# A change to a kernel

A Trainium2 kernel in raw Bass. Each change is traced through the code before it is run; then its result is given, and at the end why.

## The inputs

From the reference program:

~~~python
kernel_name = 'mk_cond_resid_d4_seqx_r8_5b4a4c'
~~~

The reference program's inputs, by name, type and shape:

~~~text
x: float32 [8, 128, 512]
itok_B_0_15: int32 [8]
itok_B_0_7: int32 [8]
itok_B_0_4: int32 [8]
itok_B_2_6: int32 [8]
L0_cond_weight: float32 [16, 512, 512]
L1_cond_W: float32 [512, 512]
L1_cond_Wr: float32 [8, 512]
L1_cond_A: float32 [8, 16, 512]
L1_cond_B: float32 [8, 512, 16]
L2_cond_weight: float32 [512, 512]
L2_cond_bias: float32 [512]
L2_cond_lora_A: float32 [5, 512, 32]
L2_cond_lora_B: float32 [512, 32]
L3_cond_W_gate: float32 [1376, 512]
L3_cond_W_up: float32 [1376, 512]
L3_cond_W_down: float32 [512, 1376]
L3_cond_A_gate: float32 [1, 16, 16, 512]
L3_cond_B_gate: float32 [1, 16, 1376, 16]
L3_cond_A_up: float32 [1, 16, 16, 512]
L3_cond_B_up: float32 [1, 16, 1376, 16]
L3_cond_A_down: float32 [1, 16, 16, 1376]
L3_cond_B_down: float32 [1, 16, 512, 16]
~~~

## The kernel

This version passes the check below. Parts that the changes do not touch are left out, as marked.

~~~python
from contextlib import ExitStack
import concourse.bass as bass
from concourse import mybir
F32 = mybir.dt.float32
F32R = mybir.dt.float32r
I32 = mybir.dt.int32
U32 = mybir.dt.uint32
ALU = mybir.AluOpType
ACT = mybir.ActivationFunctionType
AX_X = mybir.AxisListType.X
P = 128
B, S, D = 8, 128, 512
C = D // P
T = B * S
H = 2
HB = B // H
HT = T // H
E, R = 8, 16
ER = E * R
TM1 = ER + E
R2 = 32
RG = 2 * R
FC = 11
LANG_BIAS = 5.0
SCALING1 = 2.0
SCALING = 0.5
BANK = 512
KC = C - 1
WARM_UP = 9
W0_RING = 3
def bass_four_residual_layers(nc, xT, ids0, ids1, ids2, ids3, w0, w1, aw1, b1, w2, a2, b2, bias2,
                              wgu, agu, sel, bgu, wd, ad, bd, out):
    ctx = ExitStack()
    with ctx:
        base = (nc.sbuf_base + 31) // 32 * 32
        def at(name, off, shape, dt=F32):
            return nc.alloc_sbuf_tensor_at(name, [P, *shape], dt, offset=base + off)
        KB = 1024
        o_xf, o_xb, o_act = 0, 16 * KB, 48 * KB
        o_xa = o_act
        o_w0 = o_act + 32 * KB
        o_w1 = o_act + 56 * KB
        o_w2 = o_act + 72 * KB
        o_wgu = 136 * KB
# ... lines 45 to 49 left out
        o_misc = o_ad + 11 * KB
        x_f = at("x_f", o_xf, [C, T])
        xa = at("xa", o_xa, [2, C, T], F32R)
        xb = at("xb", o_xb, [2, C, T], F32R)
# ... lines 54 to 80 left out
        act_hl = at("act_hl", o_act, [FC, 2, T], F32R)
# ... lines 82 to 84 left out
        td_st = at("td_st", o_slot2 + 4 * KB, [T], F32R)
        td_uv = [at(f"td_uv{i}", o_slot2 + 2 * i * KB, [HT], F32R) for i in range(H)]
        bd_raw = at("bd_raw", o_raw, [B // 2, D])
        bd_st = at("bd_st", o_bst, [B // 2, D], F32R)
        m = [o_misc]
        def own(name, shape, dt=F32):
            n = 4
            for k in shape:
                n *= k
            t = at(name, m[0], shape, dt)
            m[0] += (n + 31) // 32 * 32
            return t
# ... lines 97 to 100 left out
        wd_hl = [own("wd_hl0", [2, FC, P], F32R), at("wd_hl1", o_xb, [2, FC, P], F32R),
                 at("wd_hl2", o_xb + 11 * KB, [2, FC, P], F32R), at("wd_hl3", o_wgu, [2, FC, P], F32R)]
# ... lines 103 to 122 left out
        bank = [ctx.enter_context(nc.psum_tensor(f"bank{i}", [P, BANK], F32)) for i in range(8)]
        def sem(name):
            return ctx.enter_context(nc.semaphore(name))
# ... lines 126 to 136 left out
        out_sent = sem("out_sent")
# ... lines 138 to 146 left out
        td_tm, td_done, down_done = sem("td_tm"), sem("td_done"), sem("down_done")
# ... lines 148 to 160 left out
        wgu_lo, bgu_ready, act_mul, act_lo = sem("wgu_lo"), sem("bgu_ready"), sem("act_mul"), sem("act_lo")
        ad_lo, down_lo, td_lo, x3_sum = sem("ad_lo"), sem("down_lo"), sem("td_lo"), sem("x3_sum")
        def w0_landed(b):
            return 16 * (b // W0_RING + (b % W0_RING > 0))
        def number(l, h, o):
            return 8 * (l - 1) + C * h + o
        def thin1_bank(h, j):
            return bank[4 + j if h == 0 else j]
        splits = ["aw1"] + [f"w1_{o}" for o in range(C)] + ["b1", "a2"] + [f"w2_{o}" for o in range(C)] + ["b2", "agu"]
        nth = {name: i + 1 for i, name in enumerate(splits)}
        def split_views(name):
            if name == "aw1":
                return aw1_raw[:], aw1_hl[:, :, 0], aw1_hl[:, :, 1]
            if name == "b1":
                return b1_raw[:], b1_hl[:, 0], b1_hl[:, 1]
            if name == "a2":
                return a2_raw[:], a2_hl[:, :, :, 0], a2_hl[:, :, :, 1]
            if name == "agu":
                return agu_raw[:], agu_hl[:, :, :, 0], agu_hl[:, :, :, 1]
            if name == "b2":
                return b2_raw[:], b2_st[:], None
            raw, hl = (w1_raw, w1_hl) if name[1] == "1" else (w2_raw, w2_hl)
            o = int(name[3:])
            return raw[:, o], hl[:, 0, o], hl[:, 1, o]
        split_source = {"aw1": (aw1_in, 16), "b1": (b1_in, 16), "a2": (a2_in, 16 * B), "agu": (agu_in, 16 * B),
                        "b2": (b2_in, 16)}
# ... lines 187 to 190 left out
        def t3_block(h, g, par):
            rows = slice(64 * par, 64 * par + 64)
            dst = t3_st[rows, g, h * HT:(h + 1) * HT].rearrange("p (q b s) -> p q b s", b=2, s=S)
            src = bank[2 + g][rows].rearrange("p (q b s) -> p q b s", b=2, s=S)
            return dst[:, :, par], src[:, :, par]
        down_splits = {
            "wd_0": (wd_in[0], 16, wd_raw[0], wd_hl[0]), "wd_1": (wd_in[1], 16, wd_raw[1], wd_hl[1]),
            "bd": (bd_in, 16 * B, bd_raw, bd_st),
            "wd_2": (wd_in[2], 16, wd_raw[2], wd_hl[2]), "wd_3": (wd_in[3], 16, wd_raw[3], wd_hl[3])}
        down_nth = {name: i + 1 for i, name in enumerate(down_splits)}
        def td_block(h, par):
            rows = slice(64 * par, 64 * par + 64)
            dst = td_st[rows, h * HT:(h + 1) * HT].rearrange("p (q b s) -> p q b s", b=2, s=S)
            src = bank[2 + h][rows].rearrange("p (q b s) -> p q b s", b=2, s=S)
            return dst[:, :, par], src[:, :, par]
        block = ctx.enter_context(nc.Block())
        @block.sync
        def _(sp):
            def id_of(src, b, last):
                return sp.value_load(src[0:1, b:b + 1], min_val=0, max_val=last)
            adapter = id_of(ids0, 0, w0.shape[0] - 1)
            for c in range(C):
                sp.dma_start(w0_raw[0][:, c], w0[adapter][:, c * D:(c + 1) * D]).then_inc(w0c_in[c], 16)
            for b in range(1, B):
                adapter = id_of(ids0, b, w0.shape[0] - 1)
                if b >= 2:
                    sp.dma_start(x_f[:, :, b * S:(b + 1) * S], xT[b]).then_inc(x_in[b], 16)
                if b == W0_RING:
                    sp.wait_ge(l0_tm, 1)
                if b > W0_RING:
                    sp.wait_ge(w0_raw_used, b - W0_RING)
                    sp.wait_ge(w0_lo, KC * (b - W0_RING))
                for k, (first, end) in enumerate(((0, 2), (2, 3), (3, 4))):
                    sp.dma_start(w0_raw[b % W0_RING][:, first:end],
                                 w0[adapter][:, first * D:end * D]).then_inc(w0_in[b % W0_RING][k], 16)
                if b == 2:
                    sp.dma_start(aw1_raw[:], aw1).then_inc(aw1_in, 16)
                    sp.dma_start(lang_i[:], ids1.partition_broadcast(P)).then_inc(lang_in, 16)
            for o in range(C):
                sp.dma_start(w1_raw[:, o], w1[:, o]).then_inc(w1_in[o], 16)
            sp.dma_start(b1_raw[:], b1).then_inc(b1_in, 16)
            sp.wait_ge(w0_raw_used, 6)
            sp.wait_ge(w0_lo, KC * 6)
            sp.dma_start(w2_raw[:], w2).then_inc(w2_in, 16)
            for b in range(B):
                sp.dma_start(a2_raw[:, b], a2[id_of(ids2, b, a2.shape[0] - 1)]).then_inc(a2_in, 16)
            sp.dma_start(b2_raw[:], b2).then_inc(b2_in, 16)
            sp.dma_start(bias_sb[:], bias2).then_inc(bias_in, 16)
            sp.dma_start(sel_raw[:], sel).then_inc(sel_in, 16)
            adapter3 = [id_of(ids3, b, agu.shape[0] - 1) for b in range(B)]
            sp.wait_ge(l0_tm, 8)
            for b in range(B):
                sp.dma_start(agu_raw[:, b], agu[adapter3[b]]).then_inc(agu_in, 16)
            def load_gate_up(fc, slot):
                sp.dma_start(wgu_raw[slot][:], wgu[fc]).then_inc(wgu_in[slot], 16)
                for b in range(B):
                    rows = slice(64 * (b % 2), 64 * (b % 2) + 64)
                    sp.dma_start(bgu_raw[slot][rows, b // 2], bgu[adapter3[b], fc]).then_inc(bgu_in[slot], 16)
            sp.wait_ge(w12_lo, nth["w2_3"])
# ... lines 250 to 258 left out
            sp.wait_ge(bgu_ready, FC - 2)
            load_gate_up(FC - 1, 0)
            for b in range(B):
                sp.dma_start(ad_raw[:, b], ad[adapter3[b]]).then_inc(ad_in, 16)
            sp.dma_start(wd_raw[0][:], wd[0]).then_inc(wd_in[0], 16)
            sp.wait_ge(wgu_lo, FC)
            sp.wait_ge(bgu_ready, FC)
            sp.dma_start(wd_raw[1][:], wd[1]).then_inc(wd_in[1], 16)
            for b in range(B):
                rows = slice(64 * (b % 2), 64 * (b % 2) + 64)
                sp.dma_start(bd_raw[rows, b // 2], bd[adapter3[b]]).then_inc(bd_in, 16)
            sp.wait_ge(down_lo, down_nth["wd_0"])
            sp.dma_start(wd_raw[2][:], wd[2]).then_inc(wd_in[2], 16)
            sp.wait_ge(up_done, 2 * FC)
            sp.dma_start(wd_raw[3][:], wd[3]).then_inc(wd_in[3], 16)
            for h in range(H):
                for o in range(C):
                    sp.wait_ge(x3_sum, C * h + o + 1)
                    cols = slice(h * HT, (h + 1) * HT)
                    sp.dma_start(out[o, :, cols], x_f[:, o, cols]).then_inc(out_sent, 16)
            sp.wait_ge(out_sent, 16 * H * C)
        @block.gpsimd
        def _(pool):
            pool.memset(ident[:], 0.0).then_inc(const_step, 1)
            pool.wait_ge(const_step, 1)
            pool.affine_select(out=ident[:], in_=ident[:], compare_op=ALU.not_equal, fill=1.0, base=0,
                               pattern=[[-1, P]], channel_multiplier=1).then_inc(ident_ready, 1)
            pool.iota(iota_e[:], [[1, E]], base=0, channel_multiplier=0,
                      allow_small_or_imprecise_dtypes=True).then_inc(iota_ready, 1)
            for b in range(1, B):
                cols = slice(b * S, (b + 1) * S)
                pool.wait_ge(x_in[b], 16)
                pool.tensor_copy(xa[:, 0, 1:C, cols], x_f[:, 1:C, cols]).then_inc(x0_hi, 1)
                pool.wait_ge(x0_hi, b)
                pool.tensor_tensor(xa[:, 1, 1:C, cols], x_f[:, 1:C, cols],
                                   xa[:, 0, 1:C, cols].bitcast(F32), ALU.subtract).then_inc(x0_lo, 1)
            pool.wait_ge(l0_tr, B)
            pool.wait_ge(w12_lo, nth["a2"])
            pool.memset(t3_st[:].bitcast(F32), 0.0).then_inc(t3_zeroed, 1)
            pool.wait_ge(sel_copied, 1)
            pool.wait_ge(hi_lo_copied, 1)
            pool.memset(td_st[:].bitcast(F32), 0.0).then_inc(td_zeroed, 1)
        @block.scalar
        def _(act):
            def high(dst, src):
                return act.activation(dst, src, ACT.Copy)
            def split_hi(name):
                s, n = split_source[name]
                act.wait_ge(s, n)
                raw, hi, _ = split_views(name)
                high(hi, raw).then_inc(w12_hi, 1)
            def copy_y0(b):
                act.wait_ge(l0_tm, b + 1)
                if b >= 2:
                    act.wait_ge(l0_tr, b - 1)
                act.activation(y0[b % 2][:], bank[b % 2][:], ACT.Copy).then_inc(y0_copied, 1)
            def x1_high(b):
                cols = slice(b * S, (b + 1) * S)
                act.wait_ge(x1_sum, b + 1)
                high(xb[:, 0, :, cols], x_f[:, :, cols]).then_inc(x1_hi, 1)
            for b in range(2):
                act.dma_start(x_f[:, :, b * S:(b + 1) * S], xT[b]).then_inc(x_in[b], 16)
            for b in range(1, B):
                if b > W0_RING:
                    act.wait_ge(l0_tm, b - W0_RING + 1)
                if b == 3:
                    split_hi("aw1")
                for k in range(KC):
                    if k == KC - 1:
                        copy_y0(b - 1)
                    act.wait_ge(w0_in[b % W0_RING][k], w0_landed(b))
                    high(w0_hl[b % W0_RING][:, 0, k], w0_raw[b % W0_RING][:, 1 + k]).then_inc(w0_hi, 1)
                if b == 7:
                    split_hi("w1_0")
                    split_hi("w1_1")
                if b >= 2:
                    x1_high(b - 2)
            split_hi("w1_2")
            copy_y0(7)
            x1_high(6)
            split_hi("w1_3")
            split_hi("b1")
            def router_exp(h):
                act.wait_ge(gap_ready, h + 1)
                act.activation(gap_e[:], gap[:], ACT.Exp).then_inc(gap_exp, 1)
            def hg_high(h):
                act.wait_ge(l1_tr, h + 1)
                high(hg_hl[:, 0, h * HT:(h + 1) * HT], bank[0][:]).then_inc(hg_hi, 1)
            def x_high(l, h, o):
                n = number(l, h, o)
                dst = (xa if l == 1 else xb)[:, 0, o, h * HT:(h + 1) * HT]
                act.wait_ge(x_sum, n + 1)
                high(dst, x_f[:, o, h * HT:(h + 1) * HT]).then_inc(x_hi, 1)
            router_exp(0)
            x1_high(7)
# ... lines 354 to 363 left out
            def t2_uv_high(h):
                act.wait_ge(l2_tm, h + 1)
                high(uv[0:2 * R2, h * HT:(h + 1) * HT], bank[h][0:2 * R2]).then_inc(t2_uv_hi, 1)
            def t2_high(h):
                act.wait_ge(t2_done, h + 1)
                high(t2_st[:, h * HT:(h + 1) * HT], bank[2 + h][:]).then_inc(t2_hi, 1)
            def gate_up_hi(fc, slot, uses, free):
                act.wait_ge(wgu_in[slot], 16 * uses)
                if free is not None:
                    act.wait_ge(up_done, free)
                high(wgu_hl[slot][:, 0], wgu_raw[slot][:]).then_inc(wgu_hi, 1)
                act.wait_ge(bgu_in[slot], 16 * B * uses)
                high(bgu_st[slot][:], bgu_raw[slot][:]).then_inc(bgu_hi, 1)
# ... lines 377 to 389 left out
            def t3_uv_high(h):
                act.wait_ge(l3_tm, h + 1)
                high(uv[0:2 * RG, h * HT:(h + 1) * HT], bank[h][0:2 * RG]).then_inc(t3_uv_hi, 1)
            def t3_high(h):
                act.wait_ge(t3_done, h + 1)
                act.wait_ge(t3_zeroed, 1)
                for g, par in T3_BLOCKS:
                    dst, src = t3_block(h, g, par)
                    high(dst, src).then_inc(t3_hi, 1)
            def silu_and_high(fc, h):
                n = 2 * fc + h
                act.wait_ge(gate_done, n + 1)
                act.activation(act_f[h][:], bank[4 + 2 * h][:], ACT.Silu).then_inc(silu_done, 1)
                act.wait_ge(act_mul, n + 1)
                high(act_hl[:, fc, 0, h * HT:(h + 1) * HT], act_f[h][:]).then_inc(act_hi, 1)
            def down_split_hi(name):
                s, n, raw, hl = down_splits[name]
                act.wait_ge(s, n)
                high(hl[:] if name == "bd" else hl[:, 0], raw[:]).then_inc(down_hi, 1)
            def td_uv_high(h):
                act.wait_ge(td_tm, h + 1)
                high(td_uv[h][0:2 * R], bank[h][0:2 * R]).then_inc(td_uv_hi, 1)
            def td_high(h):
                act.wait_ge(td_done, h + 1)
                act.wait_ge(td_zeroed, 1)
                for par in range(2):
                    dst, src = td_block(h, par)
                    high(dst, src).then_inc(td_hi, 1)
            t3_uv_high(0)
            t3_high(0)
# ... lines 420 to 452 left out
        def _(dve):
            def low(dst, src, hi):
                return dve.tensor_tensor(dst, src, hi.bitcast(F32), ALU.subtract)
            def split_lo(name):
                raw, hi, lo = split_views(name)
                dve.wait_ge(w12_hi, nth[name])
                if name == "b2":
                    low(hi[64:P], raw[64:P], hi[64:P]).then_inc(w12_lo, 1)
                else:
                    low(lo, raw, hi).then_inc(w12_lo, 1)
            def x1_add(b):
                cols = slice(b * S, (b + 1) * S)
                dve.wait_ge(l0_tr, b + 1)
                dve.tensor_tensor(x_f[:, :, cols], bank[2 + b % 2][:].rearrange("p (c t) -> p c t", c=C),
                                  x_f[:, :, cols], ALU.add).then_inc(x1_sum, 1)
            def x1_low(b):
                cols = slice(b * S, (b + 1) * S)
                dve.wait_ge(x1_hi, b + 1)
                low(xb[:, 1, :, cols], x_f[:, :, cols], xb[:, 0, :, cols]).then_inc(x1_lo, 1)
            def sum_ranks1(h, j):
                dve.wait_ge(l1_tm, HB * h + j + 1)
                dve.tensor_reduce(h_sum[h][:, j], thin1_bank(h, j)[:, 0:2 * TM1].rearrange(
                    "p (k n) -> p n k", k=2), AX_X, ALU.add).then_inc(ranks_summed, 1)
            steps = [0]
            def step(ins):
                steps[0] += 1
                ins.then_inc(router_step, 1)
                dve.wait_ge(router_step, steps[0])
            def bias_of_language():
                dve.wait_ge(lang_in, 16)
                dve.wait_ge(iota_ready, 1)
                step(dve.tensor_copy(lang_f[:], lang_i[:]))
                step(dve.tensor_tensor(lang_bias[:], iota_e[:].unsqueeze(1).to_broadcast([P, B, E]),
                                       lang_f[:].unsqueeze(2).to_broadcast([P, B, E]), ALU.is_equal))
                step(dve.tensor_scalar(lang_bias[:], lang_bias[:], LANG_BIAS, None, ALU.mult))
            for q in range(4):
                last = dve.memset(lo_rows16[32 * q:32 * q + 32], -1.0 * (q % 2))
            last.then_inc(masks_ready, 1)
            for b in range(1, B):
                if b == 3:
                    split_lo("aw1")
                for k in range(KC):
                    dve.wait_ge(w0_hi, KC * (b - 1) + k + 1)
                    low(w0_hl[b % W0_RING][:, 1, k], w0_raw[b % W0_RING][:, 1 + k],
                        w0_hl[b % W0_RING][:, 0, k]).then_inc(w0_lo, 1)
                if b == 7:
                    split_lo("w1_0")
                    split_lo("w1_1")
                x1_add(b - 1)
                if b >= 2:
                    x1_low(b - 2)
                if b == 4:
                    bias_of_language()
                if b >= 5:
                    sum_ranks1(0, b - 5)
            split_lo("w1_2")
            sum_ranks1(0, 3)
            def router(h):
                bcast = [P, HB, E]
                if h == 1:
                    for j in range(HB):
                        sum_ranks1(1, j)
                dve.wait_ge(ranks_summed, HB * h + HB)
                step(dve.tensor_tensor(logits[:], h_sum[h][:, :, ER:TM1], lang_bias[:, HB * h:HB * h + HB], ALU.add))
                for j in range(HB):
                    ins = dve.max(top_v[:, j], logits[:, j])
                step(ins)
                if h == 1:
                    dve.wait_ge(gap_exp, 1)
                dve.tensor_tensor(gap[:], top_v[:, :, 1], top_v[:, :, 0], ALU.subtract).then_inc(gap_ready, 1)
                for j in range(HB):
                    ins = dve.max_index(top_i[:, j], top_v[:, j], logits[:, j])
                step(ins)
                step(dve.tensor_copy(top_f[:], top_i[:, :, 0:2]))
                for k in range(2):
                    dve.tensor_tensor(eq[:, k], iota_e[:].unsqueeze(1).to_broadcast(bcast),
                                      top_f[:, :, k:k + 1].to_broadcast(bcast), ALU.is_equal)
                dve.wait_ge(gap_exp, h + 1)
                step(dve.tensor_scalar(gate_w[:, 0], gap_e[:], 1.0, None, ALU.add))
                step(dve.reciprocal(gate_w[:, 1], gate_w[:, 0]))
                step(dve.tensor_scalar(gate_w[:, 2], gate_w[:, 1], SCALING1, None, ALU.mult))
                step(dve.tensor_tensor(gate_w[:, 3], gate_w[:, 2], gap_e[:], ALU.mult))
                for k in range(2):
                    ins = dve.tensor_tensor(eq[:, k], eq[:, k],
                                            gate_w[:, 2 + k].unsqueeze(2).to_broadcast(bcast), ALU.mult)
                step(ins)
                step(dve.tensor_tensor(logits[:], eq[:, 0], eq[:, 1], ALU.add))
                dve.tensor_tensor(h_gated[h][:].rearrange("p j (e r) -> p j e r", e=E),
                                  h_sum[h][:, :, 0:ER].rearrange("p j (e r) -> p j e r", e=E),
                                  logits[:].unsqueeze(3).to_broadcast([P, HB, E, R]),
                                  ALU.mult).then_inc(h_gated_ready, 1)
            def hg_low(h):
                cols = slice(h * HT, (h + 1) * HT)
                dve.wait_ge(hg_hi, h + 1)
                low(hg_hl[:, 1, cols], bank[0][:], hg_hl[:, 0, cols]).then_inc(hg_lo, 1)
            def x_add(l, h, o):
                n = number(l, h, o)
                dst = x_f[:, o, h * HT:(h + 1) * HT]
                dve.wait_ge(main_done, n + 1)
                if l == 1:
                    ins = dve.tensor_tensor(dst, bank[4 + n % 4][:], dst, ALU.add)
                else:
                    ins = dve.scalar_tensor_tensor(out=dst, in0=bank[4 + n % 4][:], scalar=bias_sb[:, o:o + 1],
                                                   in1=dst, op0=ALU.add, op1=ALU.add)
                ins.then_inc(x_sum, 1)
            def x_low(l, h, o):
                cols = slice(h * HT, (h + 1) * HT)
                xs = xa if l == 1 else xb
                dve.wait_ge(x_hi, number(l, h, o) + 1)
                low(xs[:, 1, o, cols], x_f[:, o, cols], xs[:, 0, o, cols]).then_inc(x_lo, 1)
            router(0)
            split_lo("w1_3")
# ... lines 565 to 570 left out
            def residual(l, h, between):
                for o in range(C + 1):
                    if o < C:
                        x_add(l, h, o)
                    if o > 0:
                        x_low(l, h, o - 1)
                        if between:
                            split_lo(between.pop(0))
# ... lines 579 to 585 left out
            def t2_uv_low(h):
                cols = slice(h * HT, (h + 1) * HT)
                dve.wait_ge(t2_uv_hi, h + 1)
                low(uv[2 * R2:4 * R2, cols], bank[h][0:2 * R2], uv[0:2 * R2, cols]).then_inc(t2_uv_lo, 1)
            def t2_low(h):
                cols = slice(h * HT, (h + 1) * HT)
                dve.wait_ge(masks_ready, 1)
                dve.wait_ge(t2_hi, h + 1)
                dve.scalar_tensor_tensor(out=t2_st[:, cols], in0=t2_st[:, cols].bitcast(F32),
                                         scalar=lo_rows16[:, 0:1], in1=bank[2 + h][:], op0=ALU.mult,
                                         op1=ALU.add).then_inc(t2_lo, 1)
            def gate_up_lo(fc, slot, n):
                dve.wait_ge(wgu_hi, n)
                low(wgu_hl[slot][:, 1], wgu_raw[slot][:], wgu_hl[slot][:, 0]).then_inc(wgu_lo, 1)
                dve.wait_ge(bgu_hi, n)
                dve.scalar_tensor_tensor(out=bgu_st[slot][:], in0=bgu_st[slot][:].bitcast(F32),
                                         scalar=lo_rows16[:, 0:1], in1=bgu_raw[slot][:],
                                         op0=ALU.mult, op1=ALU.add).then_inc(bgu_ready, 1)
            t2_uv_low(0)
            dve.wait_ge(sel_in, 16)
# ... lines 606 to 614 left out
            def t3_uv_low(h):
                cols = slice(h * HT, (h + 1) * HT)
                dve.wait_ge(t3_uv_hi, h + 1)
                low(uv[2 * RG:4 * RG, cols], bank[h][0:2 * RG], uv[0:2 * RG, cols]).then_inc(t3_uv_lo, 1)
            def t3_low(h):
                if h == 0:
                    dve.wait_ge(hi_lo_copied, 1)
                for i, (g, par) in enumerate(T3_BLOCKS):
                    dst, src = t3_block(h, g, par)
                    dve.wait_ge(t3_hi, 4 * h + i + 1)
                    dve.scalar_tensor_tensor(out=dst, in0=dst.bitcast(F32),
                                             scalar=hi_lo[64 * par:64 * par + 64, 0:1],
                                             in1=src, op0=ALU.mult, op1=ALU.add).then_inc(t3_lo, 1)
            def mul_and_low(fc, h):
                n = 2 * fc + h
                cols = slice(h * HT, (h + 1) * HT)
                dve.wait_ge(silu_done, n + 1)
                dve.wait_ge(up_done, n + 1)
                dve.tensor_tensor(act_f[h][:], bank[5 + 2 * h][:], act_f[h][:], ALU.mult).then_inc(act_mul, 1)
                dve.wait_ge(act_hi, n + 1)
                low(act_hl[:, fc, 1, cols], act_f[h][:], act_hl[:, fc, 0, cols]).then_inc(act_lo, 1)
            def down_split_lo(name):
                _, _, raw, hl = down_splits[name]
                dve.wait_ge(down_hi, down_nth[name])
                if name == "bd":
                    dve.scalar_tensor_tensor(out=hl[:], in0=hl[:].bitcast(F32), scalar=lo_rows16[:, 0:1],
                                             in1=raw[:], op0=ALU.mult, op1=ALU.add).then_inc(down_lo, 1)
                else:
                    low(hl[:, 1], raw[:], hl[:, 0]).then_inc(down_lo, 1)
            def td_uv_low(h):
                dve.wait_ge(td_uv_hi, h + 1)
                low(td_uv[h][2 * R:4 * R], bank[h][0:2 * R], td_uv[h][0:2 * R]).then_inc(td_uv_lo, 1)
            def td_low(h):
                dve.wait_ge(td_hi, 2 * h + 2)
                for par in range(2):
                    dst, src = td_block(h, par)
                    dve.scalar_tensor_tensor(out=dst, in0=dst.bitcast(F32), scalar=hi_lo[64 * par:64 * par + 64, 0:1],
                                             in1=src, op0=ALU.mult, op1=ALU.add).then_inc(td_lo, 1)
            def x3_add(h, o):
                dst = x_f[:, o, h * HT:(h + 1) * HT]
                dve.wait_ge(down_done, C * h + o + 1)
                dve.tensor_tensor(dst, bank[4 + o][:], dst, ALU.add).then_inc(x3_sum, 1)
            t3_uv_low(0)
            t3_low(0)
            t3_uv_low(1)
            mul_and_low(0, 0)
            t3_low(1)
            mul_and_low(0, 1)
            with dve.Fori(0, 4) as i:
                for u in range(2):
                    fc = 2 * i + 1 + u
                    gate_up_lo(fc + 1, u, fc + 2)
                    for h in range(H):
                        mul_and_low(fc, h)
            dve.wait_ge(ad_hi, 1)
            low(ad_hl[:, :, :, 1], ad_raw[:], ad_hl[:, :, :, 0]).then_inc(ad_lo, 1)
            gate_up_lo(FC - 1, 0, FC)
            down_split_lo("wd_0")
            for fc in (FC - 2, FC - 1):
                for h in range(H):
                    mul_and_low(fc, h)
            down_split_lo("wd_1")
            down_split_lo("bd")
            td_uv_low(0)
            down_split_lo("wd_2")
            td_low(0)
            down_split_lo("wd_3")
            for o in range(C):
                x3_add(0, o)
            td_uv_low(1)
            td_low(1)
            for o in range(C):
                x3_add(1, o)
        @block.tensor
        def _(pe):
            def transposes(dst, srcs):
                for k, src in enumerate(srcs):
                    ins = pe.transpose(dst[:, k * P:(k + 1) * P], src, ident[:])
                return ins
            def transpose_y0(b):
                pe.wait_ge(y0_copied, b + 1)
                if b >= 2:
                    pe.wait_ge(x1_sum, b - 1)
                transposes(bank[2 + b % 2], [y0[b % 2][:, c * P:(c + 1) * P] for c in range(C)]).then_inc(l0_tr, 1)
            def thin1(h, j):
                b = HB * h + j
                cols = slice(b * S, (b + 1) * S)
                pe.wait_ge(x1_lo, b + 1)
                if h == 1:
                    pe.wait_ge(x1_sum, B)
                    pe.wait_ge(hg_lo, 1)
                for c in range(C):
                    for k in range(2):
                        ins = pe.matmul(thin1_bank(h, j)[:, 0:2 * TM1], xb[:, k, c, cols],
                                        aw1_hl[:, c].rearrange("p k n -> p (k n)"),
                                        start=(c == 0 and k == 0), stop=(c == C - 1 and k == 1))
                ins.then_inc(l1_tm, 1)
            pe.wait_ge(ident_ready, 1)
            for _ in range(WARM_UP):
                pe.matmul(bank[7][:, 0:P], ident[:], ident[:], start=True, stop=True)
            for b in range(B):
                cols = slice(b * S, (b + 1) * S)
                raw = w0_raw[b % W0_RING]
                pe.wait_ge(x_in[b], 16)
                if b >= 2:
                    pe.wait_ge(y0_copied, b - 1)
                if b == 0:
                    for c in range(C):
                        pe.wait_ge(w0c_in[c], 16)
                        ins = pe.matmul(bank[0][:], x_f[:, c, cols], raw[:, c], start=(c == 0), stop=(c == C - 1))
                else:
                    pe.wait_ge(w0_in[b % W0_RING][0], w0_landed(b))
                    pe.matmul(bank[b % 2][:], x_f[:, 0, cols], raw[:, 0], start=True,
                              stop=False).then_inc(w0_raw_used, 1)
                    pe.wait_ge(x0_lo, b)
                    hl = w0_hl[b % W0_RING]
                    for k in range(KC):
                        if k == 1:
                            transpose_y0(b - 1)
                        pe.wait_ge(w0_lo, KC * (b - 1) + k + 1)
                        pe.matmul(bank[b % 2][:], xa[:, 0, 1 + k, cols], hl[:, 0, k], start=False, stop=False)
                        pe.matmul(bank[b % 2][:], xa[:, 0, 1 + k, cols], hl[:, 1, k], start=False, stop=False)
                        ins = pe.matmul(bank[b % 2][:], xa[:, 1, 1 + k, cols], hl[:, 0, k], start=False,
                                        stop=(k == KC - 1))
                ins.then_inc(l0_tm, 1)
                if b == 3:
                    pe.wait_ge(w12_lo, nth["aw1"])
                if 3 <= b < 7:
                    thin1(0, b - 3)
            def split_product(dst, w_hi, w_lo, x, h, start, stop):
                cols = slice(h * HT, (h + 1) * HT)
                pe.matmul(dst, w_hi, x[0][:, cols], start=start, stop=False)
                pe.matmul(dst, w_hi, x[1][:, cols], start=False, stop=False)
                return pe.matmul(dst, w_lo, x[0][:, cols], start=False, stop=stop)
            def base(l, h, o):
                n = number(l, h, o)
                x, hl = (xb, w1_hl) if l == 1 else (xa, w2_hl)
                if n < 4:
                    pe.wait_ge(ranks_summed, n + 1)
                else:
                    pe.wait_ge(x_sum, n - 3)
                pe.wait_ge(w12_lo, nth[f"w{l}_{o}"])
                for c in range(C):
                    split_product(bank[4 + n % 4][:], hl[:, 0, o, c], hl[:, 1, o, c], (x[:, 0, c], x[:, 1, c]), h,
                                  c == 0, False)
            def lora1(h, o):
                n = number(1, h, o)
                cols = slice(o * P, (o + 1) * P)
                split_product(bank[4 + n % 4][:], b1_hl[:, 0, cols], b1_hl[:, 1, cols],
                              (hg_hl[:, 0], hg_hl[:, 1]), h, False, True).then_inc(main_done, 1)
            for h in range(H):
                if h == 1:
                    for j in range(HB):
                        thin1(1, j)
                for o in range(3):
                    base(1, h, o)
                    if h == 0 and o == 0:
                        transpose_y0(B - 1)
                pe.wait_ge(h_gated_ready, h + 1)
# ... lines 774 to 779 left out
            def thin(h, a_hl, x):
                for j in range(HB):
                    b = HB * h + j
                    for c in range(C):
                        for k in range(2):
                            ins = pe.matmul(bank[h][0:64, j * S:(j + 1) * S],
                                            a_hl[:, b, c].rearrange("p k r -> p (k r)"),
                                            x[:, k, c, b * S:(b + 1) * S],
                                            start=(c == 0 and k == 0), stop=(c == C - 1 and k == 1))
                return ins
            def delta2(h, o):
                pe.matmul(bank[4 + number(2, h, o) % 4][:], b2_st[:, o * P:(o + 1) * P],
                          t2_st[:, h * HT:(h + 1) * HT], start=False, stop=True).then_inc(main_done, 1)
            pe.wait_ge(w12_lo, nth["a2"])
            for h in range(H):
# ... lines 795 to 809 left out
            def thin3(h):
                pe.wait_ge(x_lo, number(2, h, C - 1) + 1)
                thin(h, agu_hl, xb).then_inc(l3_tm, 1)
            def sum_ranks(h):
                pe.wait_ge(t3_uv_lo, h + 1)
                if h == 1:
                    pe.wait_ge(t3_lo, 4)
                for g in range(2):
                    ins = pe.matmul(bank[2 + g][:], sel_r[:, g], uv[:, h * HT:(h + 1) * HT], start=True, stop=True)
                ins.then_inc(t3_done, 1)
            def gate_up_main(g, h, slot):
                for c in range(C):
                    hl = wgu_hl[slot]
                    split_product(bank[4 + 2 * h + g][:], hl[:, 0, c, g], hl[:, 1, c, g],
                                  (xb[:, 0, c], xb[:, 1, c]), h, c == 0, False)
            def gate_up_lora(g, h, slot):
                for q in range(2):
                    pair = 2 * h + q
                    ins = pe.matmul(bank[4 + 2 * h + g][:, q * 2 * S:(q + 1) * 2 * S], bgu_st[slot][:, pair, g],
                                    t3_st[:, g, pair * 2 * S:(pair + 1) * 2 * S], start=False, stop=(q == 1))
                ins.then_inc(up_done if g else gate_done, 1)
            pe.wait_ge(w12_lo, nth["agu"])
            thin3(0)
# ... lines 833 to 857 left out
                        gate_up_lora(0, h, slot)
                        pe.wait_ge(act_mul, 2 * fc - 1 + h)
                        gate_up_main(1, h, slot)
                        gate_up_lora(1, h, slot)
            def down_ranks(h):
                pe.wait_ge(act_lo, 2 * FC - 1 + h)
                for j in range(HB):
                    b = HB * h + j
                    for f in range(FC):
                        for k in range(2):
                            ins = pe.matmul(bank[h][0:2 * R, j * S:(j + 1) * S],
                                            ad_hl[:, b, f].rearrange("p k r -> p (k r)"),
                                            act_hl[:, f, k, b * S:(b + 1) * S],
                                            start=(f == 0 and k == 0), stop=(f == FC - 1 and k == 1))
                ins.then_inc(td_tm, 1)
            def down_main(h, o):
                pe.wait_ge(down_lo, down_nth[f"wd_{o}"])
                if h == 0:
                    pe.wait_ge(act_mul, 2 * FC - 1 + o // 2)
                else:
                    pe.wait_ge(x3_sum, o + 1)
                for f in range(FC):
                    split_product(bank[4 + o][:], wd_hl[o][:, 0, f], wd_hl[o][:, 1, f],
                                  (act_hl[:, f, 0], act_hl[:, f, 1]), h, f == 0, False)
            def down_lora(h, o):
                for q in range(2):
                    pair = 2 * h + q
                    ins = pe.matmul(bank[4 + o][:, q * 2 * S:(q + 1) * 2 * S], bd_st[:, pair, o * P:(o + 1) * P],
                                    td_st[:, pair * 2 * S:(pair + 1) * 2 * S], start=False, stop=(q == 1))
                ins.then_inc(down_done, 1)
            pe.wait_ge(ad_lo, 1)
            for h in range(H):
                down_ranks(h)
                down_main(h, 0)
                pe.wait_ge(td_uv_lo, h + 1)
                pe.matmul(bank[2 + h][:], sel_r[0:4 * R, 3], td_uv[h][0:4 * R], start=True,
                          stop=True).then_inc(td_done, 1)
                down_main(h, 1)
                pe.wait_ge(down_lo, down_nth["bd"])
                pe.wait_ge(td_lo, 2 * h + 2)
                down_lora(h, 0)
                down_lora(h, 1)
                for o in (2, 3):
                    down_main(h, o)
                    down_lora(h, o)
def kernel(**inputs):
    import numpy as np
    import concourse.bacc as bacc
    from concourse import mybir as mb
    from concourse.bass_utils import run_bass_kernel_spmd as run
    a = {k: np.asarray(v) for k, v in inputs.items()}
    def chunked(w):
        *lead, k, n = w.shape
        return np.moveaxis(w.reshape(*lead, k // P, P, n), -3, -2)
    def padded(w, axis):
        shape = list(w.shape)
        shape[axis] = FC * P
        z = np.zeros(shape, w.dtype)
        z[tuple(slice(0, n) for n in w.shape)] = w
        return z
    def stacked(w, copies):
        *lead, r, n = w.shape
        return np.broadcast_to(w[..., None, :, :], (*lead, copies, r, n)).reshape(*lead, copies * r, n)
    def rank_sums():
        row, col = np.arange(P)[:, None], np.arange(P)[None]
        gate_up = [(row // R % 2 == g) & (row % R == col % R) for g in range(2)]
        same = np.concatenate([*gate_up, row % R2 == col % R2, row % R == col % R], axis=1)
        return np.concatenate([same * SCALING, -(row // R % 2)], axis=1).astype(np.float32)
    t = lambda w: np.swapaxes(w, -1, -2)
    w_sq = lambda w: chunked(t(w)).reshape(P, C, C, P).transpose(0, 2, 1, 3)
    gu = lambda g, u: np.stack([g, u], axis=-2)
    bg, bu = (padded(t(a[f"L3_cond_B_{n}"][0]), 2).reshape(16, R, FC, P) for n in ("gate", "up"))
    wg, wu = (chunked(padded(t(a[f"L3_cond_W_{n}"]), 1)).reshape(P, C, FC, P) for n in ("gate", "up"))
    arrays = {
        "xT": chunked(t(a["x"])),
        "ids0": a["itok_B_0_15"][None], "ids1": a["itok_B_0_7"], "ids2": a["itok_B_0_4"][None],
        "ids3": a["itok_B_2_6"][None],
        "w0": chunked(t(a["L0_cond_weight"])).reshape(16, P, C * D),
        "w1": w_sq(a["L1_cond_W"]),
        "aw1": chunked(np.concatenate([t(a["L1_cond_A"].reshape(ER, D)), t(a["L1_cond_Wr"])], axis=1)),
        "b1": np.swapaxes(a["L1_cond_B"], 1, 2).reshape(ER, D),
        "w2": w_sq(a["L2_cond_weight"]),
        "a2": chunked(a["L2_cond_lora_A"]),
        "b2": stacked(t(a["L2_cond_lora_B"]), 4),
        "bias2": a["L2_cond_bias"].reshape(C, P).T,
        "wgu": gu(wg, wu).transpose(2, 0, 1, 3, 4),
        "agu": chunked(np.concatenate([t(a["L3_cond_A_gate"][0]), t(a["L3_cond_A_up"][0])], axis=2)),
        "sel": rank_sums(),
        "bgu": stacked(gu(bg, bu).transpose(0, 2, 1, 3, 4).reshape(16, FC, R, 2 * P), 4),
        "wd": chunked(padded(t(a["L3_cond_W_down"]), 0)).reshape(P, FC, C, P).transpose(2, 0, 1, 3),
        "ad": chunked(padded(t(a["L3_cond_A_down"][0]), 1)),
        "bd": stacked(t(a["L3_cond_B_down"][0]), 4),
    }
    nc = bacc.Bacc("TRN2", target_bir_lowering=False, num_devices=1, dynamic_dma_scratch_size=1024)
    feed, args = {}, []
    for name, v in arrays.items():
        v = np.ascontiguousarray(v)
        feed[f"in_{name}"] = v
        args.append(nc.dram_tensor(f"in_{name}", v.shape, mb.dt.from_np(v.dtype), kind="ExternalInput").ap())
    out = nc.dram_tensor("out_0", (C, P, T), mb.dt.float32, kind="ExternalOutput").ap()
    bass_four_residual_layers(nc, *args, out)
    y = run(nc, [feed], core_ids=[0]).results[0]["out_0"]
    return np.ascontiguousarray(y.reshape(D, B, S).transpose(1, 2, 0))
~~~

## The check

Each version is built for the chip and then run in the instruction-level simulator with its race detector on. The run must end, and the outputs must be finite and agree with the reference within bounds. A version can fail by a data race, a semaphore race, a deadlock, NaN or inf, wrong values, a read of memory that it has not written, or a refusal by the build. The simulator fills memory that was never written with NaN and refuses most reads of bytes that still belong to an earlier tile.

## Change 1, to the kernel above

~~~diff
--- before.py
+++ after.py
@@ -26,7 +26,7 @@
 SCALING = 0.5
 BANK = 512
 KC = C - 1
-WARM_UP = 9
+WARM_UP = 7
 W0_RING = 3
 def bass_four_residual_layers(nc, xT, ids0, ids1, ids2, ids3, w0, w1, aw1, b1, w2, a2, b2, bias2,
                               wgu, agu, sel, bgu, wd, ad, bd, out):
@@ -203,6 +203,10 @@
             dst = td_st[rows, h * HT:(h + 1) * HT].rearrange("p (q b s) -> p q b s", b=2, s=S)
             src = bank[2 + h][rows].rearrange("p (q b s) -> p q b s", b=2, s=S)
             return dst[:, :, par], src[:, :, par]
+        DOWN_PIECES = [(o, slice(h * HT, (h + 1) * HT)) for h in range(H) for o in range(C)][:-1]
+        DOWN_PIECES += [(C - 1, slice(first, first + 2 * S)) for first in (T - 4 * S, T - 2 * S)]
+        def down_bank(o, cols):
+            return bank[4 + o][:, cols.start % HT:(cols.stop - 1) % HT + 1]
         block = ctx.enter_context(nc.Block())
         @block.sync
         def _(sp):
@@ -223,7 +227,7 @@
                 for k, (first, end) in enumerate(((0, 2), (2, 3), (3, 4))):
                     sp.dma_start(w0_raw[b % W0_RING][:, first:end],
                                  w0[adapter][:, first * D:end * D]).then_inc(w0_in[b % W0_RING][k], 16)
-                if b == 2:
+                if b == 3:
                     sp.dma_start(aw1_raw[:], aw1).then_inc(aw1_in, 16)
                     sp.dma_start(lang_i[:], ids1.partition_broadcast(P)).then_inc(lang_in, 16)
             for o in range(C):
@@ -271,12 +275,10 @@
             sp.dma_start(wd_raw[2][:], wd[2]).then_inc(wd_in[2], 16)
             sp.wait_ge(up_done, 2 * FC)
             sp.dma_start(wd_raw[3][:], wd[3]).then_inc(wd_in[3], 16)
-            for h in range(H):
-                for o in range(C):
-                    sp.wait_ge(x3_sum, C * h + o + 1)
-                    cols = slice(h * HT, (h + 1) * HT)
-                    sp.dma_start(out[o, :, cols], x_f[:, o, cols]).then_inc(out_sent, 16)
-            sp.wait_ge(out_sent, 16 * H * C)
+            for i, (o, cols) in enumerate(DOWN_PIECES):
+                sp.wait_ge(x3_sum, i + 1)
+                sp.dma_start(out[o, :, cols], x_f[:, o, cols]).then_inc(out_sent, 16)
+            sp.wait_ge(out_sent, 16 * len(DOWN_PIECES))
         @block.gpsimd
         def _(pool):
             pool.memset(ident[:], 0.0).then_inc(const_step, 1)
@@ -321,7 +323,7 @@
             for b in range(1, B):
                 if b > W0_RING:
                     act.wait_ge(l0_tm, b - W0_RING + 1)
-                if b == 3:
+                if b == 4:
                     split_hi("aw1")
                 for k in range(KC):
                     if k == KC - 1:
@@ -489,7 +491,7 @@
                 last = dve.memset(lo_rows16[32 * q:32 * q + 32], -1.0 * (q % 2))
             last.then_inc(masks_ready, 1)
             for b in range(1, B):
-                if b == 3:
+                if b == 4:
                     split_lo("aw1")
                 for k in range(KC):
                     dve.wait_ge(w0_hi, KC * (b - 1) + k + 1)
@@ -501,7 +503,7 @@
                 x1_add(b - 1)
                 if b >= 2:
                     x1_low(b - 2)
-                if b == 4:
+                if b == 5:
                     bias_of_language()
                 if b >= 5:
                     sum_ranks1(0, b - 5)
@@ -650,10 +652,11 @@
                     dst, src = td_block(h, par)
                     dve.scalar_tensor_tensor(out=dst, in0=dst.bitcast(F32), scalar=hi_lo[64 * par:64 * par + 64, 0:1],
                                              in1=src, op0=ALU.mult, op1=ALU.add).then_inc(td_lo, 1)
-            def x3_add(h, o):
-                dst = x_f[:, o, h * HT:(h + 1) * HT]
-                dve.wait_ge(down_done, C * h + o + 1)
-                dve.tensor_tensor(dst, bank[4 + o][:], dst, ALU.add).then_inc(x3_sum, 1)
+            def x3_add(i):
+                o, cols = DOWN_PIECES[i]
+                dst = x_f[:, o, cols]
+                dve.wait_ge(down_done, i + 1)
+                dve.tensor_tensor(dst, down_bank(o, cols), dst, ALU.add).then_inc(x3_sum, 1)
             t3_uv_low(0)
             t3_low(0)
             t3_uv_low(1)
@@ -679,12 +682,12 @@
             down_split_lo("wd_2")
             td_low(0)
             down_split_lo("wd_3")
-            for o in range(C):
-                x3_add(0, o)
+            for i in range(C):
+                x3_add(i)
             td_uv_low(1)
             td_low(1)
-            for o in range(C):
-                x3_add(1, o)
+            for i in range(C, len(DOWN_PIECES)):
+                x3_add(i)
         @block.tensor
         def _(pe):
             def transposes(dst, srcs):
@@ -741,8 +744,9 @@
                     pe.wait_ge(w12_lo, nth["aw1"])
                 if 3 <= b < 7:
                     thin1(0, b - 3)
-            def split_product(dst, w_hi, w_lo, x, h, start, stop):
-                cols = slice(h * HT, (h + 1) * HT)
+            def split_product(dst, w_hi, w_lo, x, h, start, stop, cols=None):
+                if cols is None:
+                    cols = slice(h * HT, (h + 1) * HT)
                 pe.matmul(dst, w_hi, x[0][:, cols], start=start, stop=False)
                 pe.matmul(dst, w_hi, x[1][:, cols], start=False, stop=False)
                 return pe.matmul(dst, w_lo, x[0][:, cols], start=False, stop=stop)
@@ -870,36 +874,39 @@
                                             act_hl[:, f, k, b * S:(b + 1) * S],
                                             start=(f == 0 and k == 0), stop=(f == FC - 1 and k == 1))
                 ins.then_inc(td_tm, 1)
-            def down_main(h, o):
+            def down_main(h, i):
+                o, cols = DOWN_PIECES[i]
                 pe.wait_ge(down_lo, down_nth[f"wd_{o}"])
                 if h == 0:
                     pe.wait_ge(act_mul, 2 * FC - 1 + o // 2)
                 else:
                     pe.wait_ge(x3_sum, o + 1)
                 for f in range(FC):
-                    split_product(bank[4 + o][:], wd_hl[o][:, 0, f], wd_hl[o][:, 1, f],
-                                  (act_hl[:, f, 0], act_hl[:, f, 1]), h, f == 0, False)
-            def down_lora(h, o):
-                for q in range(2):
-                    pair = 2 * h + q
-                    ins = pe.matmul(bank[4 + o][:, q * 2 * S:(q + 1) * 2 * S], bd_st[:, pair, o * P:(o + 1) * P],
-                                    td_st[:, pair * 2 * S:(pair + 1) * 2 * S], start=False, stop=(q == 1))
+                    split_product(down_bank(o, cols), wd_hl[o][:, 0, f], wd_hl[o][:, 1, f],
+                                  (act_hl[:, f, 0], act_hl[:, f, 1]), h, f == 0, False, cols)
+            def down_lora(i):
+                o, cols = DOWN_PIECES[i]
+                for first in range(cols.start, cols.stop, 2 * S):
+                    pair_cols = slice(first, first + 2 * S)
+                    ins = pe.matmul(down_bank(o, pair_cols), bd_st[:, first // (2 * S), o * P:(o + 1) * P],
+                                    td_st[:, pair_cols], start=False, stop=(pair_cols.stop == cols.stop))
                 ins.then_inc(down_done, 1)
             pe.wait_ge(ad_lo, 1)
             for h in range(H):
+                i = C * h
                 down_ranks(h)
-                down_main(h, 0)
+                down_main(h, i)
                 pe.wait_ge(td_uv_lo, h + 1)
                 pe.matmul(bank[2 + h][:], sel_r[0:4 * R, 3], td_uv[h][0:4 * R], start=True,
                           stop=True).then_inc(td_done, 1)
-                down_main(h, 1)
+                down_main(h, i + 1)
                 pe.wait_ge(down_lo, down_nth["bd"])
                 pe.wait_ge(td_lo, 2 * h + 2)
-                down_lora(h, 0)
-                down_lora(h, 1)
-                for o in (2, 3):
-                    down_main(h, o)
-                    down_lora(h, o)
+                down_lora(i)
+                down_lora(i + 1)
+                for i in range(C * h + 2, C if h == 0 else len(DOWN_PIECES)):
+                    down_main(h, i)
+                    down_lora(i)
 def kernel(**inputs):
     import numpy as np
     import concourse.bacc as bacc
~~~

### Trace

1. Hunks in order.
- `WARM_UP` 9 to 7: fewer warm-up matmuls into bank 7.
- `DOWN_PIECES`, `down_bank`: new list of (o, column slice), and a view of banks 4 to 7.
- sync: `aw1` and `lang_i` loads move from b == 2 to b == 3.
- sync tail: output DMAs follow `DOWN_PIECES`; `x3_sum` and `out_sent` counts follow it.
- scalar and vector: the `aw1` split moves from b == 3 to b == 4; `bias_of_language` moves from 4 to 5.
- vector: `x3_add(i)` works on pieces, with `down_done` and `x3_sum`.
- tensor: `split_product` gains `cols`; `down_main`, `down_lora` and the last loop follow pieces.

2. Warm-up: the seven matmuls write `bank[7][:, 0:P]`, and no semaphore counts them. Bank 7 is next used by `thin1_bank(0, 3)`, on the same engine with start=True. This closes.

3. Piece values. T = 1024, HT = 512, S = 128. The comprehension gives 8 entries and `[:-1]` drops (3, 512:1024). Two are then added: (3, 512:768) and (3, 768:1024). Nine pieces: 0 to 3 for h = 0, 4 to 6 are o = 0 to 2 for h = 1, and 7 and 8 are both o = 3. `down_bank`: 0:512 gives 0:512, 512:1024 gives 0:512, 512:768 gives 0:256, and 768:1024 gives 512-based 256:512. All nine views are in range and cover each column once.

4. Does the moved `aw1` load starve a wait? Sync at b = 3 passes `l0_tm >= 1`, issues the three w0 loads, then aw1. The PE at b = 3 finishes `l0_tm` 4, then waits `w12_lo >= 1`. Scalar at b = 4 first waits `l0_tm >= 2`, already met, then runs `split_hi("aw1")`. Before that, at b = 3, it needs `l0_tm >= 3` for `copy_y0(2)` and `x1_sum >= 2` for `x1_high(1)`; the vector engine gives the latter at b = 2 after `transpose_y0(1)`. Vector at b = 3 needs `l0_tr >= 3`, given by `transpose_y0(2)` inside the PE's b = 3, before the aw1 wait. It then reaches `split_lo("aw1")`. There is no cycle.

5. Is the split count still right? `nth["aw1"]` is 1, and the w1 splits still come at b = 7 and after the loop, so `w12_hi` and `w12_lo` keep their order. `thin1(0, 0)` needs `x1_lo >= 1`, from b = 2 on vector. `sum_ranks1(0, 0)` is at vector b = 5, after the aw1 split at b = 4. That is consistent.

6. Could a later writer reach the aw1 staging bytes earlier than its new readers finish? The address is in left-out lines. The w1 loads follow sync's b = 7, which waits `w0_lo >= 12`; vector reaches 12 only at the end of its b = 4, after the aw1 low split. The printed later loads on that queue are therefore behind the readers.

7. Language bias: `lang_in` is still awaited in `bias_of_language`, and `router_step` is incremented through the same counter on one queue. Outside `bias_of_language`, `lang_bias` is first read in `router(0)`, after the loop. b = 5 precedes it, with `step` waits.

8. Semaphores of the tail. `down_lora` increments `down_done` once per piece: 4 for h = 0, then 5, giving 9. `x3_add(i)` waits i + 1 and increments `x3_sum`. Vector runs pieces 0 to 3, the td work of h = 1, then 4 to 8. Sync waits 1 to 9 and finally `16 * 9`. In `down_main`, h = 1 waits `x3_sum >= o + 1`; pieces 7 and 8 both wait for 4, met by piece 3. There is no hang and no missing output.

9. Values. Piece 7: `first` = 512, `bd_st` pair 2, view 0:256. Piece 8: `first` = 768, pair 3, view 256:512. Pieces 0 to 6 take two pairs, with stop on the second. The data operand in `split_product` uses the global `cols`, matching widths 256 or 512. The inner `for ... i` overwrites `i` only after its earlier uses, and it is reset at the next h. The products are complete.

10. Accumulation bits in bank 7. Piece 8's first matmul has start=True. The Trainium skill (PSUM) states that this clears the bits over the whole 2 KiB bank but not the data. Piece 7's last matmul precedes it in PE program order, and nothing accumulates into 0:256 again. Values in 0:256 stay.

11. Is vector's read of piece 7 kept apart from the PE's writes of piece 8? Piece 7 ends with `ins.then_inc(down_done, 1)`, giving 8. Vector, at `x3_add(7)`, passes `down_done >= 8` and reads `bank[7][:, 0:256]` on 128 partitions. The PE goes straight on to `down_main(1, 8)`, whose waits are `down_lo` for wd_3 (already met) and `x3_sum >= 4` (already met). `x3_add(7)` raises `x3_sum` to 8, a value no PE wait asks for. So 33 main matmuls of 256 columns and one lora matmul write `bank[7][:, 256:512]` while vector reads the same bank in all four quadrants.

12. Are disjoint columns enough? The Trainium skill (PSUM) says no: a TensorE write and a VectorE read in one bank and quadrant at once raise `PSUM_COLLISION`, also at disjoint columns, and it asks for guarding by bank × quadrant. It adds that a colliding read mostly returns wrong data.

13. Did the earlier version have this in its tail? There o = 3 of h = 1 was one group: the PE's last write to bank 7 preceded `down_done` 8, and the PE then issued nothing. Pieces 4 to 6 keep that shape, since the PE moves to another bank while vector reads. In h = 0, piece 3's bank 7 is read by `x3_add(3)`, and the PE returns to it only after `x3_sum >= 4`. Only the 7 to 8 pair is unordered.

14. Remaining accesses: the output DMA of piece 7 reads `x_f[:, 3, 512:768]` while vector updates 768:1024, which are disjoint SBUF bytes. `act_hl`, `wd_hl[3]`, `bd_st` and `td_st` are only read. Nothing is out of range, and every new PSUM view lies in one bank.

15. Weighing. Order, counts, values and addresses hold. The one fault is bank 7: PE writes for piece 8 against vector's read for piece 7, with no wait between them and near-certain overlap, because both start when piece 7 ends. The doubt is whether the checker compares by bank or only by bytes; the check names PSUM bank conflicts as races. The forecast is a bank conflict in the last `x3_add` pair.

Verdict before the run: it fails with a data race (chance of passing: 33 in 100).

### Result

The version failed with a data race.

~~~text
PsumBankConflict: PSUM bank conflict (core 0): DVE READ(bank7) and the earlier PE WRITE(bank7) both use PSUM bank 7, partitions 0-31, and nothing orders them: the earlier instruction is PE instruction #1635 and engine DVE is only synchronized with PE instructions through #1616.
Prior Instruction I-3279 :  PE Matmult out=[dt.float32@bank7_set+256:[[512, 128], [1, 256]]] in=[dt.float32r@act_hl_89_set+13056:[[22528, 128], [1, 256]], dt.float32r@wd_hl3_107_set+768:[[2816, 128], [1, 128]]] start_tensor_calc=False stop_tensor_calc=False tile_size=(128, 128) tile_position=(0, 0) 
Current Instruction I-1881 : DVE TensorTensor wait:S[down_done]>=8 out=[dt.float32@x_f_49_set+3584:[[4096, 128], [1, 256]]] in=[dt.float32@bank7_set:[[512, 128], [1, 256]], dt.float32@x_f_49_set+3584:[[4096, 128], [1, 256]]] op=AluOpType.add  update:S[x3_sum]++1
~~~

## Trying a fix

Step 11 found this: the DVE read of `bank7` columns 0:256 behind `down_done` >= 8 is `x3_add(7)`, the PE write at `bank7_set+256` is piece 8. Piece 8 needs another bank; bank 0 is free after the existing `td_uv_lo` wait, so no new stall is required.

~~~diff
--- before.py
+++ after.py
@@ -207,5 +207,6 @@
         DOWN_PIECES += [(C - 1, slice(first, first + 2 * S)) for first in (T - 4 * S, T - 2 * S)]
         def down_bank(o, cols):
-            return bank[4 + o][:, cols.start % HT:(cols.stop - 1) % HT + 1]
+            own_bank = bank[0] if (o, cols.start) == (C - 1, T - 2 * S) else bank[4 + o]
+            return own_bank[:, cols.start % HT:(cols.stop - 1) % HT + 1]
         block = ctx.enter_context(nc.Block())
         @block.sync
~~~

Main, lora and add all take their view from `down_bank`, so piece 8 moves whole to bank 0, while pieces 3 and 7 stay in bank 7. The last printed readers of bank 0, `td_uv_high(0)` and `td_uv_low(0)`, finish before `td_uv_lo` reaches 1, which the PE awaits in h = 0. Semaphore counts stay. The remaining risk is a use of bank 0 in the left-out scalar tail, or a second fault in the final instructions; both look unlikely. Chance of passing: 93 in 100.

The patched version passed the check.

The run confirms that the version with piece 8 in bank 0 passes; it was not run on a chip. The patch cures the fault: the PE writes and the vector read now use different banks, and no wait is added, so the overlap of pieces 7 and 8 stays. Nothing of the change is given up. A PE wait for `x3_sum` >= 8 before piece 8 would also order the pair, but would lose that overlap.

## Why change 1 failed

The deciding rule is the Trainium skill's (PSUM) and the message's: guard by bank × quadrant, not by address. Before the change, the last chunk was one group, and the PE issued nothing more into bank 7 once it was counted.

The fault is a real one for the chip: the skill states that a PE write and a VectorE read in one bank and quadrant at the same time raise `PSUM_COLLISION`, disjoint columns included, mostly with wrong data read. Not run on a chip.

The trace in hindsight. The forecast was right. Steps 11 and 12 decided it, and they hold. Step 13 correctly named what protected the earlier tail. One clause of step 15 is false: the check as printed lists a data race but does not name PSUM bank conflicts. The result settles step 15's doubt: the checker compares banks, since the two column ranges do not overlap. Step 6 did not know the `aw1` staging address, which stands in left-out lines, and rested on the order of the printed loads and waits; the patched version passed with that load moved. Its last sentence is too broad: it holds from the w1 loads on, but the sync loads of b = 4 to 6 wait for at most `w0_lo` >= 9, which vector reaches at its b = 3, before the `aw1` low split.

To carry over. When a change splits one PSUM accumulation group into pieces with separate completion counts, check that the PE's next piece uses another bank or other quadrants, or waits for the reader of the previous piece; disjoint columns of one bank in the same quadrant do not separate them.
